# A change to a kernel

A Trainium2 kernel in raw Bass. Each change is traced through the code before it is run; then its result is given, and at the end why.

## The inputs

From the reference program:

~~~python
kernel_name = 'mk_vit_tower_postln_d1_tok_img768_r4_eac02f'
~~~

The reference program's inputs, by name, type and shape:

~~~text
x: float32 [16, 96, 96, 3]
L0_tok_W: float32 [768, 192]
L0_tok_b: float32 [192]
L0_attn_w_qkv: float32 [2304, 192]
L0_attn_w_out: float32 [192, 768]
L0_attn_b_out: float32 [192]
L0_attn_scale: float32 [12]
L0_ffn_Wr: float32 [192, 8]
L0_ffn_br: float32 [8]
L0_ffn_Wgu: float32 [8, 192, 384]
L0_ffn_bgu: float32 [8, 384]
L0_ffn_Wd: float32 [8, 192, 192]
L0_ffn_bd: float32 [8, 192]
~~~

## The kernel

This version passes the check below. Parts that the changes do not touch are left out, as marked.

~~~python
import math
import concourse.bass as bass
from concourse import mybir
from contextlib import ExitStack
D = 192
DA, DB = 128, 64
PD, NC = 768, 6
B, SEQ = 16, 36
T = B * SEQ
TH = T // 2
H, DH = 12, 64
NP = H // 2
E, FI = 8, 192
NPAIR = E // 2
NT = 3 * NPAIR
IMG = 3
GRP = IMG * SEQ
SIZES = [GRP] * (B // IMG) + [SEQ * (B % IMG)] * (B % IMG > 0)
OFFS = [GRP * g for g in range(len(SIZES))]
NG = len(SIZES)
NU = 2 * NG
BANK = 512
HB = 3
LN_EPS, NORM_EPS = 1e-5, 1e-8
ALPHA, LIMIT = 1.702, 7.0
GLU_LIMIT = LIMIT / (1.0 + math.exp(-ALPHA * LIMIT))
MASKED = -2.0 ** 126
C_TOKB, C_BOUT, C_SCALE, C_BR, C_BGU, C_IOTA, C_WR, C_BD = 0, 2, 4, 10, 18, 42, 50, 66
C_SMALL = C_BD + D
TD = 96
LAST_LO = 2 * NT - 2
NACT = 6
XW = T + 2 * 128
STG = 6
STGW = 768
def vit_layer(nc, xw_in, w_qkv_a, w_qkv_b, w_out, w_gu_a, w_gu_b, w_down, small, out):
    f32, f32r, bf16, u32 = mybir.dt.float32, mybir.dt.float32r, mybir.dt.bfloat16, mybir.dt.uint32
    ALU = mybir.AluOpType
    ACT = mybir.ActivationFunctionType
    X = mybir.AxisListType.X
    ctx = ExitStack()
    with ctx:
        def sb(name, shape, dt=f32):
            return ctx.enter_context(nc.sbuf_tensor(name, shape, dt))
        def sem(name):
            return ctx.enter_context(nc.semaphore(name))
        def f(ap):
            return ap.bitcast(f32)
# ... lines 49 to 55 left out
        h1T = reg_r[:, 8064:8064 + 3 * T].rearrange("p (k n) -> p k n", k=3)
# ... lines 57 to 59 left out
        V = reg_x[:, 0:NG * PD].rearrange("p (g n) -> p g n", g=NG)
# ... lines 61 to 63 left out
        upw = reg_q[:, 1152:2304].rearrange("p (s n) -> p s n", s=4)
# ... lines 65 to 72 left out
        PT = reg_p[:, 12 * GRP:24 * GRP].rearrange("p (k n) -> p k n", k=2)
        wout = sb("wout", [128, NP, D])
        sm = sb("sm", [128, C_SMALL])
# ... lines 76 to 82 left out
        h1 = sb("h1", [128, 2, D])
        w2T = sb("w2T", [128, T], f32r)
# ... lines 85 to 89 left out
        ident = sb("ident", [128, 128])
# ... lines 91 to 93 left out
        onehot = sb("onehot", [128, E * 128], f32r)
# ... lines 95 to 101 left out
        bup1 = sb("bup1", [128, NT])
# ... lines 103 to 113 left out
        lg = sb("lg", [128, 8])
# ... lines 115 to 119 left out
        w2 = sb("w2", [128, 128])
        ps = ctx.enter_context(nc.psum_tensor("ps", [128, 8, BANK], f32))
        def halves(bank):
            return ps[:, bank:bank + 2, 0:TH]
        def two(ap):
            return ap.rearrange("p (a n) -> p a n", a=2)
# ... lines 126 to 147 left out
        P_GU = [(6, 7), (8, 9), (11, 12), (14, 15)]
        P_WD = [10, 13, 16]
# ... lines 150 to 154 left out
        def raw_piece(k):
            return stage[:, k % STG, :]
        def arrival(k):
            return s_piece[k], 16 * len(pieces[k])
        def gu_place(s):
            return (s + 3) % NPAIR
        def piece_dst(k):
            if k < 6:
                return wqkv[:, k // 2, k % 2]
            s = [i for i in range(NPAIR) if k in P_GU[i]][0]
            return wgu[:, gu_place(s), P_GU[s].index(k)]
        def lo_done(k):
            return (s_wlod, k + 1) if k < 2 else (s_wlop, w_count(k))
        def w_count(k):
            return k - 1 + sum(1 for i in P_WD if i <= k)
# ... lines 170 to 172 left out
        def slot_read(use):
            n = uses.index(use)
            if n < 4:
                return None
            kind, j = uses[n - 4]
            return {"qk": s_raw, "sum": s_root, "v": s_vev}[kind], j + 1
        def s_bank(u):
            return 2 * (u % 2)
        O_BANK, W_COL = 6, HB * GRP
        L_BANK, HT_COL, LG_COL = 7, 0, W_COL + GRP
        ACC = 6
        def place(n):
            return n if n < Z0_AT else n + 1
        Z0_AT = NT + 4
        def e_bank(n):
            return 3 * (place(n) % 2)
        def z_bank(a):
            return 3 * ((Z0_AT if a == 0 else 2 * NT + 1) % 2)
        block = ctx.enter_context(nc.Block())
        @block.sync
        def _(sp):
            for c in range(NC):
                sp.dma_start(xs[:, c], xw_in[c]).then_inc(s_x[c], 16)
                if c == 0:
                    sp.dma_start(sm[:, :], small).then_inc(s_small, 16)
            for k in range(len(pieces)):
                if k >= STG:
                    sp.wait_ge(*lo_done(k - STG))
                for src, p0, p1 in pieces[k]:
                    sp.dma_start(raw_piece(k)[p0:p1, :], src).then_inc(s_piece[k], 16)
                if k == 5:
                    sp.dma_start(wout[:, :, :], w_out).then_inc(s_wo, 16)
            for j in range(6):
                sp.wait_ge(s_res, j + 1)
                sp.dma_start(out[TD * j:TD * j + TD, :], res[0:TD, j, :]).then_inc(s_out, 16)
            sp.wait_ge(s_out, 16 * 6)
        @block.gpsimd
        def _(pool):
# ... lines 211 to 215 left out
            def fill(ap, base, pattern, value, n):
                pool.wait_ge(s_sel, n)
                nc.gpsimd.affine_select(out=ap, in_=ap, compare_op=ALU.not_equal, fill=value, base=base,
                                        pattern=pattern, channel_multiplier=1).then_inc(s_sel, 1)
# ... lines 220 to 245 left out
            def add_square(m):
                pool.wait_ge(s_sq, m + 1)
                if m > 7:
                    pool.wait_ge(s_ssk, m - 7)
                nc.gpsimd.tensor_tensor(ss[:, 1], ss[:, 1], sq[:, m % 3], ALU.add).then_inc(s_ssk, 1)
# ... lines 251 to 254 left out
            def k_norm(g):
                n, o = SIZES[g], OFFS[g]
                kk = qk[:, NP:2 * NP, o:o + n]
                if g == 1:
                    pool.wait_ge(s_r, 2)
                    pool.wait_ge(s_raw, 12)
                nc.gpsimd.tensor_tensor(kk, kk, rnorm[:, 1:2, o:o + n].to_broadcast([128, NP, n]),
                                        ALU.mult).then_inc(s_kn, 1)
            def probs(u):
                n = SIZES[u // 2]
                pool.wait_ge(s_rinv, u + 1)
                pp = Pr[0:n, u % 2, 0:6 * n].rearrange("p (h j) -> p h j", h=6)
                nc.gpsimd.tensor_tensor(pp, pp, rinv[0:n, u % 2, :].unsqueeze(2).to_broadcast([n, 6, n]),
                                        ALU.mult).then_inc(s_p, 1)
            def root(g, n, ve, done):
                pool.wait_ge(ve, g + 1)
                nc.gpsimd.tensor_tensor(rstd[0:n, :], var_e[0:n, :], half[0:n, :], ALU.pow).then_inc(done, 1)
            def gap_exp(g):
                n = SIZES[g]
                pool.wait_ge(s_gap, g + 1)
                nc.gpsimd.tensor_tensor(rt[0:n, 3:4], euler[0:n, :], rt[0:n, 2:3], ALU.pow).then_inc(s_egap, 1)
            def z_root(a):
                pool.wait_ge(s_zve, a + 1)
                nc.gpsimd.tensor_tensor(zrstd[0:TD, a, :], zvar[0:TD, a, :], half[0:TD, :].to_broadcast([TD, 3]),
                                        ALU.pow).then_inc(s_zrstd, 1)
            def act_lo(n):
                pool.wait_ge(s_ahi, n + 1)
                nc.gpsimd.tensor_tensor(acts[:, n % NACT, 1], act_f[:, n % 4], f(acts[:, n % NACT, 0]),
                                        ALU.subtract).then_inc(s_alo, 1)
# ... lines 284 to 298 left out
            w_lo(16)
            root(4, SIZES[4], s_ve, s_rstd)
            gap_exp(3)
            act_lo(0)
            act_lo(1)
            root(5, SIZES[5], s_ve, s_rstd)
            gap_exp(4)
            act_lo(2)
            gap_exp(5)
            for n in range(3, LAST_LO):
                act_lo(n)
                if n == NT + 8:
                    z_root(0)
            z_root(1)
        @block.scalar
        def _(act):
            def x_hi(c):
                act.wait_ge(s_x[c], 16)
                nc.scalar.activation(xw[:, c, 0, :], xs[:, c, :], ACT.Copy).then_inc(s_xhi, 1)
            def w_hi(k):
                act.wait_ge(*arrival(k))
                raw = raw_piece(k)
                if k in P_WD:
                    c = 4 * P_WD.index(k)
                    dst = wd[:, c:c + 4, 0:D]
                    raw = raw.rearrange("p (c n) -> p c n", c=4)
                else:
                    dst = piece_dst(k)[:, 0, :]
                    if k >= 8:
                        act.wait_ge(s_v, NG)
                nc.scalar.activation(dst, raw, ACT.Copy).then_inc(s_whi, 1)
            act.wait_ge(s_small, 16)
            nc.scalar.activation(small_hi[:, :], sm[:, C_WR:C_SMALL], ACT.Copy).then_inc(s_smhi, 1)
# ... lines 332 to 339 left out
            def h_bias(t):
                act.wait_ge(s_htlo, t + 1)
                act.wait_ge(s_smprep, 4)
                nc.scalar.activation(two(hb[:, t]), halves(4 + 2 * t), ACT.Identity,
                                     bias=tbo[:, t:t + 1]).then_inc(s_hb, 1)
            h_bias(0)
            h_bias(1)
            def square(m):
                act.wait_ge(s_qk, m + 1)
                if 4 <= m % NP:
                    act.wait_ge(s_ssk if m >= NP else s_ssq, m % NP - 3)
                elif m > NP:
                    act.wait_ge(s_ssq, 5)
                dst = ss[:, m // NP] if m % NP == 0 else sq[:, m % 3]
                nc.scalar.activation(two(dst), halves(slot["qk", m]), ACT.Square).then_inc(s_sq, 1)
            def root(t):
                act.wait_ge(s_fold, t + 1)
                nc.scalar.activation(two(rnorm[:, t]), halves(slot["sum", t]), ACT.Sqrt).then_inc(s_root, 1)
            def first_root(t):
                act.wait_ge(s_rec0, t + 1)
                nc.scalar.activation(rnorm[:, t, 0:GRP], rnorm[:, t, 0:GRP], ACT.Sqrt).then_inc(s_r0, 1)
            def norm_ln(t):
                act.wait_ge(s_root, t + 1)
                nc.scalar.activation(rnorm[:, t, GRP:T], rnorm[:, t, GRP:T], ACT.Ln, bias=small_eps[:, :])\
                    .then_inc(s_nln, 1)
            def norm_exp(t):
                act.wait_ge(s_nln, t + 1)
                nc.scalar.activation(rnorm[:, t, GRP:T], rnorm[:, t, GRP:T], ACT.Exp, scale=-0.5).then_inc(s_r, 1)
            def v_evac(g):
                n = SIZES[g]
                act.wait_ge(s_v, g + 1)
                act.wait_ge(s_vev, g)
                nc.scalar.activation(V[0:n, g].rearrange("p (a n) -> p a n", a=2),
                                     ps[0:n, slot["v", g]:slot["v", g] + 2, 0:PD // 2], ACT.Copy).then_inc(s_vev, 1)
# ... lines 374 to 390 left out
            def exps(u):
                n = SIZES[u // 2]
                act.wait_ge(s_sub, u + 1)
                if u >= 2:
                    act.wait_ge(s_pt, u - 1)
                b = s_bank(u)
                nc.scalar.activation(Pr[0:n, u % 2, 0:6 * n].rearrange("p (b n) -> p b n", b=2),
                                     ps[0:n, b:b + 2, 0:HB * n], ACT.Exp).then_inc(s_e, 1)
            def pt_evac(u):
                n = SIZES[u // 2]
                act.wait_ge(s_pt, u + 1)
                if u >= 2:
                    act.wait_ge(s_pv, u - 1)
                nc.scalar.activation(PT[0:n, u % 2, 0:6 * n].rearrange("p (b n) -> p b n", b=2),
                                     ps[0:n, 4:6, 0:HB * n], ACT.Copy).then_inc(s_ptev, 1)
            def o_evac(u):
                g, j = divmod(u, 2)
                n = SIZES[g]
                act.wait_ge(s_pv, u + 1)
                if g >= 2:
                    act.wait_ge(s_op, g - 1)
                nc.scalar.activation(oT[:, g % 2, 3 * j:3 * j + 3, 0:n],
                                     ps[:, O_BANK, 0:HB * n].rearrange("p (m n) -> p m n", m=3), ACT.Copy)\
                    .then_inc(s_oev, 1)
            def h1_evac(g):
                n, o = SIZES[g], OFFS[g]
                act.wait_ge(s_ht, g + 1)
                nc.scalar.activation(h1T[:, 0:2, o:o + n],
                                     ps[:, O_BANK, HT_COL:HT_COL + 2 * n].rearrange("p (k n) -> p k n", k=2),
                                     ACT.Copy).then_inc(s_h1hi, 1)
            def choose(g):
                n = SIZES[g]
                iota = sm[0:n, C_IOTA:C_IOTA + 8]
                act.wait_ge(s_idx, g + 1)
                if g >= 1:
                    act.wait_ge(s_w2, 2 * g)
                for j in range(2):
                    nc.scalar.activation(far[0:n, j, :], iota, ACT.Abs, bias=rt[0:n, j:j + 1], scale=-1.0)\
                        .then_inc(s_far, 1)
                act.wait_ge(s_p1, g + 1)
                nc.scalar.activation(p2[0:n, :], rt[0:n, 4:6], ACT.Copy, scale=rt[0:n, 3:4]).then_inc(s_p2, 1)
                act.wait_ge(s_far, 2 * g + 2)
                act.wait_ge(s_p2, g + 1)
                if g >= 1:
                    act.wait_ge(s_wt, g)
                for j, prob in enumerate((rt[0:n, 4:6], p2[0:n, :])):
                    nc.scalar.activation(w2[0:n, 0:64].rearrange("p (a e) -> p a e", a=2)[:, :, 8 * j:8 * j + 8],
                                         far[0:n, j:j + 1, :].to_broadcast([n, 2, 8]), ACT.Relu,
                                         bias=prob[:, 0:1], scale=prob[:, 1:2]).then_inc(s_w2, 1)
            def w2_hi(g):
                n, o = SIZES[g], OFFS[g]
                act.wait_ge(s_wt, g + 1)
                act.wait_ge(s_lgm, min(g + 2, NG))
                nc.scalar.activation(w2T[:, o:o + n], ps[:, O_BANK, W_COL:W_COL + n], ACT.Copy).then_inc(s_w2hi, 1)
            def expert(n):
                c = n % NT
                cg = C_BGU + 6 * (c // 3) + c % 3
                act.wait_ge(s_gm, n + 1)
                if n >= 4:
                    act.wait_ge(s_act, n - 3)
                nc.scalar.activation(glu[:, n % 4], ps[:, e_bank(n), 0:TH], ACT.Gelu_apprx_sigmoid,
                                     bias=sm[:, cg:cg + 1]).then_inc(s_glu, 1)
            def act_hi(n):
                act.wait_ge(s_act, n + 1)
                if n >= NACT:
                    act.wait_ge(s_dn, n - NACT + 1)
                nc.scalar.activation(acts[:, n % NACT, 0], act_f[:, n % 4], ACT.Copy).then_inc(s_ahi, 1)
            def z_scale(i):
                act.wait_ge(s_zrstd, 1)
                act.wait_ge(s_znb, 1)
                nc.scalar.activation(res[0:TD, i, :], zs[0:TD, i, :], ACT.Identity, bias=znb[0:TD, i:i + 1],
                                     scale=zrstd[0:TD, 0, i:i + 1]).then_inc(s_res, 1)
            def z_copy(a):
                act.wait_ge(s_dn, NT * (a + 1))
                if a == 1:
                    act.wait_ge(s_zt, 1)
                nc.scalar.activation(zT[:, 0], ps[:, ACC, 0:TH], ACT.Copy).then_inc(s_z, 1)
            def z_evac():
                act.wait_ge(s_zt, 1)
                nc.scalar.activation(zs[0:TD, 0:2, :], ps[0:TD, z_bank(0), 0:2 * D].rearrange("p (i n) -> p i n", i=2),
                                     ACT.Copy).then_inc(s_zs, 1)
                nc.scalar.activation(zs[0:TD, 2, :], ps[0:TD, z_bank(0) + 1, 0:D], ACT.Copy).then_inc(s_zs, 1)
# ... lines 473 to 487 left out
                    w_hi(k + 5)
            o_evac(10)
            pt_evac(11)
            w2_hi(2)
            expert(0)
            o_evac(11)
            choose(3)
            expert(1)
            act_hi(0)
            h1_evac(4)
            expert(2)
            act_hi(1)
            w2_hi(3)
            expert(3)
            act_hi(2)
            choose(4)
            h1_evac(5)
            expert(4)
            act_hi(3)
            w2_hi(4)
            expert(5)
            act_hi(4)
            choose(5)
            expert(6)
            act_hi(5)
            w2_hi(5)
            for n in range(7, 2 * NT):
                expert(n)
                act_hi(n - 1)
                if n == NT + 3:
                    z_copy(0)
                if n == NT + 4:
                    z_evac()
                if n == 2 * NT - 2:
                    for i in range(3):
                        z_scale(i)
            act_hi(2 * NT - 1)
            z_copy(1)
        @block.vector
        def _(dve):
            def x_lo(c):
                dve.wait_ge(s_x[c], 16)
                dve.wait_ge(s_xhi, c)
                nc.vector.tensor_tensor(xw[:, c, 1, :], xs[:, c, :], f(xw[:, c, 0, :]), ALU.subtract).then_inc(s_xlo, 1)
            def w_lo(k):
                dve.wait_ge(*arrival(k))
                dve.wait_ge(s_whi, k + 1)
                dst = piece_dst(k)
                nc.vector.tensor_tensor(dst[:, 1, :], raw_piece(k), f(dst[:, 0, :]), ALU.subtract).then_inc(s_wlod, 1)
            nc.vector.memset(small_eps[:, :], NORM_EPS)
            dve.wait_ge(s_small, 16)
            nc.vector.reciprocal(inv_scale[:, :], sm[:, C_SCALE:C_SCALE + NP]).then_inc(s_smprep, 1)
            nc.vector.tensor_scalar_add(bup1[:, :], sm[:, C_BGU:C_BGU + 2 * NT].rearrange(
                "p (s u k) -> p s u k", s=NPAIR, u=2)[:, :, 1], 1.0).then_inc(s_smprep, 1)
# ... lines 542 to 564 left out
            def raw(m):
                dve.wait_ge(s_sq, m + 1)
                if m < NP:
                    nc.vector.tensor_scalar(two(qk[:, m]), halves(slot["qk", m]), inv_scale[:, m:m + 1], None,
                                            ALU.mult).then_inc(s_raw, 1)
                else:
                    nc.vector.tensor_copy(two(qk[:, m]), halves(slot["qk", m])).then_inc(s_raw, 1)
            def add_square(m):
                if m > 1:
                    dve.wait_ge(s_ssq, m - 1)
                nc.vector.tensor_tensor(ss[:, 0], ss[:, 0], sq[:, m % 3], ALU.add).then_inc(s_ssq, 1)
            def first_norm(t):
                dve.wait_ge(s_root, t + 1)
                nc.vector.tensor_scalar_add(rnorm[:, t, 0:GRP], rnorm[:, t, 0:GRP], NORM_EPS).then_inc(s_eps0, 1)
                dve.wait_ge(s_eps0, t + 1)
                nc.vector.reciprocal(rnorm[:, t, 0:GRP], rnorm[:, t, 0:GRP]).then_inc(s_rec0, 1)
# ... lines 581 to 590 left out
            def v_evac(g):
                n = SIZES[g]
                dve.wait_ge(s_v, g + 1)
                if g == NG - 1:
                    dve.wait_ge(s_vev, g)
                nc.vector.tensor_copy(V[0:n, g].rearrange("p (a n) -> p a n", a=2),
                                      ps[0:n, slot["v", g]:slot["v", g] + 2, 0:PD // 2]).then_inc(s_vev, 1)
            def first_k():
                kk = qk[:, NP:2 * NP, 0:GRP]
                dve.wait_ge(s_r0, 2)
                dve.wait_ge(s_raw, 12)
                nc.vector.tensor_tensor(kk, kk, rnorm[:, 1:2, 0:GRP].to_broadcast([128, NP, GRP]),
                                        ALU.mult).then_inc(s_kn0, 1)
# ... lines 604 to 636 left out
            def statistics(g, src, st_done, mv_done, ve_done):
                n = src.shape[0]
                nc.vector.bn_stats(stats[0:n, :], src).then_inc(st_done, 1)
                dve.wait_ge(st_done, g + 1)
                nc.vector.bn_aggr(mv[0:n, :], stats[0:n, :]).then_inc(mv_done, 1)
                dve.wait_ge(mv_done, g + 1)
                nc.vector.tensor_scalar_add(var_e[0:n, :], mv[0:n, 1:2], LN_EPS).then_inc(ve_done, 1)
            def ln1_stats(g):
                n = SIZES[g]
                dve.wait_ge(s_op, g + 1)
                if g >= 1:
                    dve.wait_ge(s_h1, g)
                statistics(g, ps[0:n, L_BANK, 0:D], s_st, s_mv, s_ve)
            def ln1(g):
                n = SIZES[g]
                dve.wait_ge(s_rstd, g + 1)
                if g >= 2:
                    dve.wait_ge(s_ht, g - 1)
                nc.vector.tensor_scalar(h1[0:n, g % 2, 0:D], ps[0:n, L_BANK, 0:D], mv[0:n, 0:1], rstd[0:n, 0:1],
                                        ALU.subtract, ALU.mult).then_inc(s_h1, 1)
            def h1_lo(g):
                n, o = SIZES[g], OFFS[g]
                dve.wait_ge(s_h1hi, g + 1)
                nc.vector.tensor_tensor(h1T[:, 2, o:o + n], ps[:, O_BANK, HT_COL:HT_COL + n], f(h1T[:, 0, o:o + n]),
                                        ALU.subtract).then_inc(s_h1lo, 1)
                nc.vector.tensor_tensor(h1T[up, 1, o:o + n], ps[up, O_BANK, HT_COL + n:HT_COL + 2 * n],
                                        f(h1T[up, 1, o:o + n]), ALU.subtract).then_inc(s_h1lo, 1)
            def router_top(g):
                n = SIZES[g]
                dve.wait_ge(s_lgm, g + 1)
                if g >= 1:
                    dve.wait_ge(s_w2hi, g)
                    dve.wait_ge(s_w2, 2 * g)
                nc.vector.tensor_tensor(lg[0:n, :], ps[0:n, O_BANK, LG_COL:LG_COL + 8], sm[0:n, C_BR:C_BR + 8],
                                        ALU.add).then_inc(s_lg, 1)
                if g >= 1:
                    w2_lo(g - 1)
                dve.wait_ge(s_lg, g + 1)
                nc.vector.max(top[0:n, :], lg[0:n, :]).then_inc(s_top, 1)
                dve.wait_ge(s_top, g + 1)
                nc.vector.tensor_scalar(rt[0:n, 2:3], top[0:n, 1:2], top[0:n, 0:1], None, ALU.subtract)\
                    .then_inc(s_gap, 1)
                nc.vector.max_index(top_i[0:n, :], top[0:n, :], lg[0:n, :]).then_inc(s_ti, 1)
                dve.wait_ge(s_ti, g + 1)
                nc.vector.tensor_copy(rt[0:n, 0:2], top_i[0:n, 0:2]).then_inc(s_idx, 1)
            def router_weights(g):
                n = SIZES[g]
                dve.wait_ge(s_egap, g + 1)
                nc.vector.tensor_scalar(rt[0:n, 6:7], rt[0:n, 3:4], 1.0, None, ALU.add).then_inc(s_rs, 1)
                nc.vector.tensor_scalar(rt[0:n, 7:8], rt[0:n, 3:4], -1.0, -1.0, ALU.mult, ALU.add).then_inc(s_rs, 1)
                dve.wait_ge(s_rs, 2 * g + 2)
                nc.vector.reciprocal(rt[0:n, 4:6], rt[0:n, 6:8]).then_inc(s_p1, 1)
            def w2_lo(g):
                n, o = SIZES[g], OFFS[g]
                dve.wait_ge(s_w2hi, g + 1)
                nc.vector.tensor_tensor(w2T[32:48, o:o + n], ps[32:48, O_BANK, W_COL:W_COL + n],
                                        f(w2T[32:48, o:o + n]), ALU.subtract).then_inc(s_w2lo, 1)
            def expert_in(n):
                c = n % NT
                b = e_bank(n)
                dve.wait_ge(s_um, n + 1)
                if n >= 4:
                    dve.wait_ge(s_act, n - 3)
                nc.vector.tensor_scalar(upw[:, n % 4], ps[:, b + 1, 0:TH], bup1[:, c:c + 1], LIMIT + 1,
                                        ALU.add, ALU.min).then_inc(s_u, 1)
                if n >= 1:
                    expert_act(n - 1)
                dve.wait_ge(s_bm, n + 1)
                dve.wait_ge(s_u, n + 1)
                nc.vector.scalar_tensor_tensor(out=upw[:, n % 4], in0=upw[:, n % 4], scalar=1.0 - LIMIT,
                                               in1=ps[:, b + 2, 0:TH], op0=ALU.max, op1=ALU.mult).then_inc(s_b, 1)
            def expert_act(n):
                dve.wait_ge(s_glu, n + 1)
                dve.wait_ge(s_b, n + 1)
                if n >= 4:
                    dve.wait_ge(s_alo, min(n - 3, LAST_LO))
                nc.vector.scalar_tensor_tensor(out=act_f[:, n % 4], in0=glu[:, n % 4], scalar=GLU_LIMIT,
                                               in1=upw[:, n % 4], op0=ALU.min, op1=ALU.mult).then_inc(s_act, 1)
            def act_lo(n):
                dve.wait_ge(s_ahi, n + 1)
                nc.vector.tensor_tensor(acts[:, n % NACT, 1], act_f[:, n % 4], f(acts[:, n % NACT, 0]),
                                        ALU.subtract).then_inc(s_alod, 1)
            def z_tail(a):
                dve.wait_ge(s_dn, NT * (a + 1))
                if a == 1:
                    dve.wait_ge(s_zt, 1)
                nc.vector.tensor_copy(zT[:, 1], ps[:, ACC + 1, 0:TH]).then_inc(s_zd, 1)
            def z_tile(a, i):
                if a == 0:
                    return zs[0:TD, i, :]
                return ps[0:TD, z_bank(1) + i // 2, D * (i % 2):D * (i % 2) + D]
            def ln2_stats(a, i):
                if a == 0:
                    dve.wait_ge(s_zs, 2)
                else:
                    dve.wait_ge(s_zt, 2)
                nc.vector.bn_stats(zstats[0:TD, i, :], z_tile(a, i)).then_inc(s_zst, 1)
                dve.wait_ge(s_zst, 3 * a + i + 1)
                nc.vector.bn_aggr(zmv[0:TD, a, i, :], zstats[0:TD, i, :]).then_inc(s_zmv, 1)
            def ln2_var(a):
                dve.wait_ge(s_zmv, 3 * a + 3)
                nc.vector.tensor_scalar_add(zvar[0:TD, a, :], zmv[0:TD, a, :, 1], LN_EPS).then_inc(s_zve, 1)
            def ln2_scale(a):
                dve.wait_ge(s_zrstd, a + 1)
                dve.wait_ge(s_res, 3)
                for i in range(3):
                    nc.vector.tensor_scalar(res[0:TD, 3 * a + i, :], z_tile(a, i), zmv[0:TD, a, i, 0:1],
                                            zrstd[0:TD, a, i:i + 1], ALU.subtract, ALU.mult).then_inc(s_res, 1)
# ... lines 745 to 761 left out
                    router_weights(k // 2 - 3)
                if k >= 5 and k % 2 == 1:
                    h1_lo(k // 2 - 2)
            ln1_stats(4)
            router_top(3)
            ln1(4)
            expert_in(0)
            router_weights(3)
            expert_in(1)
            h1_lo(4)
            expert_in(2)
            ln1_stats(5)
            ln1(5)
            router_top(4)
            expert_in(3)
            router_weights(4)
            h1_lo(5)
            expert_in(4)
            router_top(5)
            expert_in(5)
            router_weights(5)
            expert_in(6)
            for n in range(7, 2 * NT):
                expert_in(n)
                if n == 7:
                    w2_lo(5)
                if n == NT + 3:
                    z_tail(0)
# ... lines 790 to 792 left out
                    ln2_var(0)
                if n == NT + 10:
                    dve.wait_ge(s_zrstd, 1)
                    nc.vector.scalar_tensor_tensor(out=znb[0:TD, :], in0=zmv[0:TD, 0, :, 0], scalar=-1.0,
                                                   in1=zrstd[0:TD, 0, :], op0=ALU.mult, op1=ALU.mult).then_inc(s_znb, 1)
            act_lo(2 * NT - 2)
            expert_act(2 * NT - 1)
            act_lo(2 * NT - 1)
            z_tail(1)
            for i in range(3):
                ln2_stats(1, i)
            ln2_var(1)
            ln2_scale(1)
        @block.tensor
        def _(pe):
            mm = nc.tensor.matmul
            def keep_warm(n):
                for _ in range(n):
                    mm(ps[:, 3, :], filler[:, 0:128], filler[:, :], start=True, stop=True)
# ... lines 812 to 831 left out
            def wide(bank, w_a, w_b, x, a):
                cols = slice(TH * a, TH * a + TH)
                out_ap = ps[:, bank, 0:TH]
                mm(out_ap, w_a(0), x[:, 0, cols], start=True, stop=False)
                mm(out_ap, w_a(1), x[:, 0, cols], start=False, stop=False)
                mm(out_ap, w_a(0), x[:, 2, cols], start=False, stop=False)
                mm(out_ap, w_b(0), x[:, 1, cols], start=False, stop=False)
                return mm(out_ap, w_b(1), x[:, 1, cols], start=False, stop=True)
# ... lines 840 to 871 left out
            def norm_sum(t):
                pe.wait_ge(s_sel, 9)
                pe.wait_ge(s_ssk if t else s_ssq, 5)
                pe.wait_ge(*slot_read(("sum", t)))
                for a in range(2):
                    last = mm(ps[:, slot["sum", t] + a, 0:TH], fold[:, :], ss[:, t, TH * a:TH * a + TH],
                              start=True, stop=True)
                last.then_inc(s_fold, 1)
# ... lines 880 to 940 left out
            def p_transpose(u):
                n = SIZES[u // 2]
                if u == 0:
                    pe.wait_ge(s_vev, NG - 1)
                else:
                    pe.wait_ge(s_ptev, u)
                pe.wait_ge(s_p, u + 1)
                for i in range(2):
                    for m in range(3):
                        last = nc.tensor.transpose(ps[0:n, 4 + i, m * n:(m + 1) * n],
                                                   Pr[0:n, u % 2, (3 * i + m) * n:(3 * i + m + 1) * n], ident[0:n, 0:n])
                last.then_inc(s_pt, 1)
            def weighted(u):
                g, j = divmod(u, 2)
                n = SIZES[g]
                pe.wait_ge(s_ptev, u + 1)
                if u == 0:
                    pe.wait_ge(s_vev, NG)
                else:
                    pe.wait_ge(s_oev, u)
                if u >= 4 and u % 2 == 0:
                    pe.wait_ge(s_h1lo, u - 2)
                if u >= 7 and u % 2 == 1:
                    pe.wait_ge(s_w2lo, (u - 5) // 2)
                if u >= 5 and u % 2 == 1:
                    pe.wait_ge(s_lg, (u - 3) // 2)
                for m in range(3):
                    for i in range(2):
                        c = 128 * (3 * j + m) + 64 * i
                        last = mm(ps[64 * i:64 * i + 64, O_BANK, m * n:(m + 1) * n], V[0:n, g, c:c + 64],
                                  PT[0:n, u % 2, (3 * i + m) * n:(3 * i + m + 1) * n], start=True, stop=True)
                last.then_inc(s_pv, 1)
            def project(g):
                n, o = SIZES[g], OFFS[g]
                pe.wait_ge(s_oev, 2 * g + 2)
                if g == 0:
                    pe.wait_ge(s_wo, 16)
                    pe.wait_ge(s_hb, 2)
                else:
                    pe.wait_ge(s_h1, g)
                tok = slice(o, o + n)
                for m in range(NP):
                    mm(ps[0:n, L_BANK, 0:D], oT[:, g % 2, m, 0:n], wout[:, m, :], start=(m == 0), stop=False,
                       skip_group_check=True)
                mm(ps[0:n, L_BANK, 0:DA], hb[:, 0, tok], ident[:, :], start=False, stop=False, skip_group_check=True)
                mm(ps[0:n, L_BANK, DA:D], hb[:, 1, tok], ident[:, 0:DB], start=False, stop=True,
                   skip_group_check=True).then_inc(s_op, 1)
            def h1_transpose(g):
                n = SIZES[g]
                pe.wait_ge(s_oev, min(2 * g + 4, NU))
                if g >= 1:
                    pe.wait_ge(s_lg, g)
                if g >= 2:
                    pe.wait_ge(s_w2lo, g - 1)
                pe.wait_ge(s_h1, g + 1)
                nc.tensor.transpose(ps[:, O_BANK, HT_COL:HT_COL + n], h1[0:n, g % 2, 0:DA], ident[0:n, 0:n])
                for i in range(2):
                    last = mm(ps[64 * i:64 * i + 64, O_BANK, HT_COL + n:HT_COL + 2 * n], h1[0:n, g % 2, DA:D],
                              ident[0:n, 0:n], start=True, stop=True, skip_group_check=True)
                last.then_inc(s_ht, 1)
            def logits(g):
                n, o = SIZES[g], OFFS[g]
                tok = slice(o, o + n)
                pe.wait_ge(s_h1lo, 2 * (g + 1))
                pe.wait_ge(s_oev, min(2 * g + 5, NU))
                out_ap = ps[0:n, O_BANK, LG_COL:LG_COL + 8]
                a_hi, a_lo, b_hi, b_lo = small_hi[:, 0:8], small_lo[:, 0:8], small_hi[:, 8:16], small_lo[:, 8:16]
                mm(out_ap, h1T[:, 0, tok], a_hi, start=True, stop=False, skip_group_check=True)
                mm(out_ap, h1T[:, 0, tok], a_lo, start=False, stop=False, skip_group_check=True)
                mm(out_ap, h1T[:, 2, tok], a_hi, start=False, stop=False, skip_group_check=True)
                mm(out_ap, h1T[:, 1, tok], b_hi, start=False, stop=False, skip_group_check=True)
                mm(out_ap, h1T[:, 1, tok], b_lo, start=False, stop=True, skip_group_check=True).then_inc(s_lgm, 1)
            def w_transpose(g):
                n = SIZES[g]
                pe.wait_ge(s_w2, 2 * g + 2)
                pe.wait_ge(s_oev, min(2 * g + 7, NU))
                pe.wait_ge(s_h1lo, 2 * min(g + 2, NG))
                if g >= 1:
                    pe.wait_ge(s_w2lo, g)
                pe.wait_ge(s_lg, g + 1)
                nc.tensor.transpose(ps[:, O_BANK, W_COL:W_COL + n], w2[0:n, :], ident[0:n, 0:n]).then_inc(s_wt, 1)
            def expert(n):
                a, c = divmod(n, NT)
                s, k = divmod(c, 3)
                cols = slice(TH * a, TH * a + TH)
                b = e_bank(n)
                if n == 0:
                    pe.wait_ge(s_e, NU)
                    pe.wait_ge(s_h1lo, 6)
                    pe.wait_ge(s_w2lo, 3)
                if n == 1:
                    pe.wait_ge(s_ptev, NU)
                if n == NT:
                    pe.wait_ge(s_h1lo, 2 * NG)
                if a == 0 and k == 0:
                    pe.wait_ge(*lo_done(P_GU[s][1]))
                back = [q for q in range(2 * NT) if place(q) == place(n) - 2]
                if place(n) - 2 == Z0_AT:
                    pe.wait_ge(s_zs, 2)
                for u in range(2):
                    if back:
                        pe.wait_ge((s_glu, s_u)[u], back[0] + 1)
                    part = slice(384 * u + 128 * k, 384 * u + 128 * k + 128)
                    last = wide(b + u, lambda j: wgu[:, gu_place(s), 0, j, part],
                                lambda j: wgu[:, gu_place(s), 1, j, part], h1T, a)
                    last.then_inc((s_gm, s_um)[u], 1)
                if back:
                    pe.wait_ge(s_b, back[0] + 1)
                if n == NT:
                    pe.wait_ge(s_w2lo, NG)
                first = 256 * s + (0, 128, 64)[k]
                mm(ps[:, b + 2, 0:TH], onehot[:, first:first + 128], w2T[:, cols], start=True, stop=True)\
                    .then_inc(s_bm, 1)
            def residual(a):
                if a == 0:
                    pe.wait_ge(s_oev, NU)
                    pe.wait_ge(s_w2lo, NG)
                    pe.wait_ge(s_lg, NG)
                else:
                    pe.wait_ge(s_z, 1)
                    pe.wait_ge(s_zd, 1)
                cols = slice(TH * a, TH * a + TH)
                mm(ps[:, ACC, 0:TH], ident_r[:, :], h1T[:, 0, cols], start=True, stop=False, skip_group_check=True)
                mm(ps[:, ACC, 0:TH], ident_r[:, :], h1T[:, 2, cols], start=False, stop=False, skip_group_check=True)
                mm(ps[:, ACC + 1, 0:TH], ident_r[:, :], h1T[:, 1, cols], start=True, stop=False, skip_group_check=True)
                for part in (bd_hi, bd_lo):
                    mm(ps[:, ACC, 0:TH], part[:, 0:DA], w2T[:, cols], start=False, stop=False, skip_group_check=True)
                    mm(ps[0:64, ACC + 1, 0:TH], part[:, DA:D], w2T[:, cols], start=False, stop=False,
                       skip_group_check=True)
            def down(n):
                a, c = divmod(n, NT)
                if a == 0 and c % 4 == 0:
                    pe.wait_ge(*lo_done(P_WD[c // 4]))
                pe.wait_ge(*((s_alo, n + 1) if n < LAST_LO else (s_alod, n + 1 - LAST_LO)))
                hi, lo = acts[:, n % NACT, 0], acts[:, n % NACT, 1]
                end = c == NT - 1
                mm(ps[:, ACC, 0:TH], wd[:, c, 0:DA], hi, start=False, stop=False, skip_group_check=True)
                mm(ps[:, ACC, 0:TH], wd[:, c, 256:384], hi, start=False, stop=False, skip_group_check=True)
                mm(ps[:, ACC, 0:TH], wd[:, c, 0:DA], lo, start=False, stop=end, skip_group_check=True)
                mm(ps[:, ACC + 1, 0:TH], wd[:, c, 128:256], hi, start=False, stop=False, skip_group_check=True)
                mm(ps[0:64, ACC + 1, 0:TH], wd[:, c, 128:192], lo, start=False, stop=end, skip_group_check=True)\
                    .then_inc(s_dn, 1)
            def z_tiles(a):
                b = z_bank(a)
                pe.wait_ge(s_z, a + 1)
                pe.wait_ge(s_zd, a + 1)
                if a == 0:
                    pe.wait_ge(s_glu, Z0_AT - 1)
                    pe.wait_ge(s_u, Z0_AT - 1)
                else:
                    pe.wait_ge(s_glu, 2 * NT)
                    pe.wait_ge(s_u, 2 * NT)
                for i in range(3):
                    o = D * (i % 2)
                    tok = slice(TD * i, TD * i + TD)
                    nc.tensor.transpose(ps[0:TD, b + i // 2, o:o + DA], zT[:, 0, tok], ident[:, :])
                    last = mm(ps[0:TD, b + i // 2, o + DA:o + D], zT[:, 1, tok], fold[:, 0:DB], start=True, stop=True)
                last.then_inc(s_zt, 1)
# ... lines 1099 to 1116 left out
                if k >= 3 and k % 2 == 1:
                    project(k // 2 - 1)
            weighted(10)
            p_transpose(11)
            w_transpose(2)
            logits(3)
            expert(0)
            weighted(11)
            expert(1)
            h1_transpose(4)
            project(5)
            expert(2)
            w_transpose(3)
            logits(4)
            expert(3)
            h1_transpose(5)
            expert(4)
            w_transpose(4)
            logits(5)
            expert(5)
            expert(6)
            expert(7)
            w_transpose(5)
            expert(8)
            residual(0)
            for n in range(9, 2 * NT):
                expert(n)
                if n == NT + 4:
                    residual(1)
                    z_tiles(0)
                if n < NT:
                    for j in range(3 * n - 27, 3 * n - 24):
                        down(j)
                elif n > NT:
                    down(n - 4)
            for n in range(2 * NT - 4, 2 * NT):
                down(n)
            z_tiles(1)
def kernel(x, L0_tok_W, L0_tok_b, L0_attn_w_qkv, L0_attn_w_out, L0_attn_b_out, L0_attn_scale, L0_ffn_Wr, L0_ffn_br,
           L0_ffn_Wgu, L0_ffn_bgu, L0_ffn_Wd, L0_ffn_bd):
# ... lines 1157 to 1159 left out
    def arr(a):
        return np.asarray(a)
# ... lines 1162 to 1167 left out
    def tiles(a):
        lead = a.shape[0]
        a = a.reshape(lead, NPAIR, 2, 2, FI)
        full = a[..., :DA].transpose(0, 1, 3, 2, 4).reshape(lead, NPAIR, 2, 2 * DA)
        rest = a[..., DA:].transpose(0, 1, 3, 2, 4).reshape(lead, NPAIR, 2, 2 * DB)
        return np.concatenate([full, rest], axis=3).reshape(lead, NPAIR, 6 * 128)
# ... lines 1174 to 1194 left out
    for name, a in ins.items():
        arrays[name] = np.ascontiguousarray(a)
        aps.append(nc.dram_tensor(name, a.shape, mybir.dt.float32, kind="ExternalInput").ap())
    out = nc.dram_tensor("out", (T, D), mybir.dt.float32, kind="ExternalOutput").ap()
# ... lines 1199 to 1202 left out
~~~

## The check

Each version is built for the chip and then run in the instruction-level simulator with its race detector on. The run must end, and the outputs must be finite and agree with the reference within bounds. A version can fail by a data race, a semaphore race, a deadlock, NaN or inf, wrong values, a read of memory that it has not written, or a refusal by the build. The simulator fills memory that was never written with NaN and refuses most reads of bytes that still belong to an earlier tile. The race detector takes semaphore waits and drains, with what follows from them, as order. Queue order serves between TensorE's matmuls and transposes, except in the row-tile case below; on another engine it does not order a compute instruction's write after an earlier compute instruction's read, whatever the distance. It also counts as data races, when nothing orders them, two engines on one PSUM bank and 32-partition quadrant, reads included; two matmuls from different row tiles of one tiling mode into one bank and quadrant; and two Pool instructions in which different Q7 cores both read or both write the same 16 partitions, the cores being counted from each operand's start partition. A wait on an engine's compute instruction covers its earlier compute instructions. Most reads of SBUF or PSUM bytes last written under another tensor's name are refused, padding included.

## Change 1, to the kernel above

~~~diff
--- before.py
+++ after.py
@@ -180,14 +180,19 @@
             return 2 * (u % 2)
         O_BANK, W_COL = 6, HB * GRP
         L_BANK, HT_COL, LG_COL = 7, 0, W_COL + GRP
-        ACC = 6
+        ACC = 4
+        B_BANK = O_BANK
+        def ht_bank(g):
+            return O_BANK if g < 4 else L_BANK
+        def wt_bank(g):
+            return O_BANK if g < 3 else L_BANK
         def place(n):
             return n if n < Z0_AT else n + 1
         Z0_AT = NT + 4
         def e_bank(n):
-            return 3 * (place(n) % 2)
+            return 2 * (place(n) % 2)
         def z_bank(a):
-            return 3 * ((Z0_AT if a == 0 else 2 * NT + 1) % 2)
+            return 2 * ((Z0_AT if a == 0 else 2 * NT + 1) % 2)
         block = ctx.enter_context(nc.Block())
         @block.sync
         def _(sp):
@@ -302,10 +307,13 @@
             act_lo(0)
             act_lo(1)
             root(5, SIZES[5], s_ve, s_rstd)
+            act_lo(2)
+            act_lo(3)
             gap_exp(4)
-            act_lo(2)
+            act_lo(4)
+            act_lo(5)
             gap_exp(5)
-            for n in range(3, LAST_LO):
+            for n in range(6, LAST_LO):
                 act_lo(n)
                 if n == NT + 8:
                     z_root(0)
@@ -416,7 +424,7 @@
                 n, o = SIZES[g], OFFS[g]
                 act.wait_ge(s_ht, g + 1)
                 nc.scalar.activation(h1T[:, 0:2, o:o + n],
-                                     ps[:, O_BANK, HT_COL:HT_COL + 2 * n].rearrange("p (k n) -> p k n", k=2),
+                                     ps[:, ht_bank(g), HT_COL:HT_COL + 2 * n].rearrange("p (k n) -> p k n", k=2),
                                      ACT.Copy).then_inc(s_h1hi, 1)
             def choose(g):
                 n = SIZES[g]
@@ -441,7 +449,7 @@
                 n, o = SIZES[g], OFFS[g]
                 act.wait_ge(s_wt, g + 1)
                 act.wait_ge(s_lgm, min(g + 2, NG))
-                nc.scalar.activation(w2T[:, o:o + n], ps[:, O_BANK, W_COL:W_COL + n], ACT.Copy).then_inc(s_w2hi, 1)
+                nc.scalar.activation(w2T[:, o:o + n], ps[:, wt_bank(g), W_COL:W_COL + n], ACT.Copy).then_inc(s_w2hi, 1)
             def expert(n):
                 c = n % NT
                 cg = C_BGU + 6 * (c // 3) + c % 3
@@ -491,29 +499,29 @@
             w2_hi(2)
             expert(0)
             o_evac(11)
+            expert(1)
             choose(3)
-            expert(1)
+            h1_evac(4)
             act_hi(0)
-            h1_evac(4)
+            act_hi(1)
             expert(2)
-            act_hi(1)
+            act_hi(2)
+            expert(3)
+            act_hi(3)
             w2_hi(3)
-            expert(3)
-            act_hi(2)
             choose(4)
+            expert(4)
             h1_evac(5)
-            expert(4)
-            act_hi(3)
+            act_hi(4)
+            expert(5)
+            act_hi(5)
             w2_hi(4)
-            expert(5)
-            act_hi(4)
             choose(5)
-            expert(6)
-            act_hi(5)
-            w2_hi(5)
-            for n in range(7, 2 * NT):
+            for n in range(6, 2 * NT):
                 expert(n)
-                act_hi(n - 1)
+                act_hi(n)
+                if n == 7:
+                    w2_hi(5)
                 if n == NT + 3:
                     z_copy(0)
                 if n == NT + 4:
@@ -521,7 +529,6 @@
                 if n == 2 * NT - 2:
                     for i in range(3):
                         z_scale(i)
-            act_hi(2 * NT - 1)
             z_copy(1)
         @block.vector
         def _(dve):
@@ -657,9 +664,9 @@
             def h1_lo(g):
                 n, o = SIZES[g], OFFS[g]
                 dve.wait_ge(s_h1hi, g + 1)
-                nc.vector.tensor_tensor(h1T[:, 2, o:o + n], ps[:, O_BANK, HT_COL:HT_COL + n], f(h1T[:, 0, o:o + n]),
+                nc.vector.tensor_tensor(h1T[:, 2, o:o + n], ps[:, ht_bank(g), HT_COL:HT_COL + n], f(h1T[:, 0, o:o + n]),
                                         ALU.subtract).then_inc(s_h1lo, 1)
-                nc.vector.tensor_tensor(h1T[up, 1, o:o + n], ps[up, O_BANK, HT_COL + n:HT_COL + 2 * n],
+                nc.vector.tensor_tensor(h1T[up, 1, o:o + n], ps[up, ht_bank(g), HT_COL + n:HT_COL + 2 * n],
                                         f(h1T[up, 1, o:o + n]), ALU.subtract).then_inc(s_h1lo, 1)
             def router_top(g):
                 n = SIZES[g]
@@ -667,7 +674,7 @@
                 if g >= 1:
                     dve.wait_ge(s_w2hi, g)
                     dve.wait_ge(s_w2, 2 * g)
-                nc.vector.tensor_tensor(lg[0:n, :], ps[0:n, O_BANK, LG_COL:LG_COL + 8], sm[0:n, C_BR:C_BR + 8],
+                nc.vector.tensor_tensor(lg[0:n, :], ps[0:n, ht_bank(g), LG_COL:LG_COL + 8], sm[0:n, C_BR:C_BR + 8],
                                         ALU.add).then_inc(s_lg, 1)
                 if g >= 1:
                     w2_lo(g - 1)
@@ -689,22 +696,24 @@
             def w2_lo(g):
                 n, o = SIZES[g], OFFS[g]
                 dve.wait_ge(s_w2hi, g + 1)
-                nc.vector.tensor_tensor(w2T[32:48, o:o + n], ps[32:48, O_BANK, W_COL:W_COL + n],
+                nc.vector.tensor_tensor(w2T[32:48, o:o + n], ps[32:48, wt_bank(g), W_COL:W_COL + n],
                                         f(w2T[32:48, o:o + n]), ALU.subtract).then_inc(s_w2lo, 1)
-            def expert_in(n):
+            def up_in(n):
                 c = n % NT
-                b = e_bank(n)
                 dve.wait_ge(s_um, n + 1)
                 if n >= 4:
                     dve.wait_ge(s_act, n - 3)
-                nc.vector.tensor_scalar(upw[:, n % 4], ps[:, b + 1, 0:TH], bup1[:, c:c + 1], LIMIT + 1,
+                nc.vector.tensor_scalar(upw[:, n % 4], ps[:, e_bank(n) + 1, 0:TH], bup1[:, c:c + 1], LIMIT + 1,
                                         ALU.add, ALU.min).then_inc(s_u, 1)
-                if n >= 1:
-                    expert_act(n - 1)
+            def weigh(n):
                 dve.wait_ge(s_bm, n + 1)
                 dve.wait_ge(s_u, n + 1)
                 nc.vector.scalar_tensor_tensor(out=upw[:, n % 4], in0=upw[:, n % 4], scalar=1.0 - LIMIT,
-                                               in1=ps[:, b + 2, 0:TH], op0=ALU.max, op1=ALU.mult).then_inc(s_b, 1)
+                                               in1=ps[:, B_BANK, 0:TH], op0=ALU.max, op1=ALU.mult).then_inc(s_b, 1)
+            def expert_in(n):
+                up_in(n)
+                weigh(n)
+                expert_act(n)
             def expert_act(n):
                 dve.wait_ge(s_glu, n + 1)
                 dve.wait_ge(s_b, n + 1)
@@ -765,22 +774,26 @@
             ln1_stats(4)
             router_top(3)
             ln1(4)
-            expert_in(0)
+            up_in(0)
             router_weights(3)
-            expert_in(1)
+            up_in(1)
+            weigh(0)
+            expert_act(0)
             h1_lo(4)
+            weigh(1)
+            expert_act(1)
+            ln1_stats(5)
             expert_in(2)
-            ln1_stats(5)
             ln1(5)
+            expert_in(3)
             router_top(4)
-            expert_in(3)
+            expert_in(4)
             router_weights(4)
             h1_lo(5)
-            expert_in(4)
+            expert_in(5)
             router_top(5)
-            expert_in(5)
+            expert_in(6)
             router_weights(5)
-            expert_in(6)
             for n in range(7, 2 * NT):
                 expert_in(n)
                 if n == 7:
@@ -796,7 +809,6 @@
                     nc.vector.scalar_tensor_tensor(out=znb[0:TD, :], in0=zmv[0:TD, 0, :, 0], scalar=-1.0,
                                                    in1=zrstd[0:TD, 0, :], op0=ALU.mult, op1=ALU.mult).then_inc(s_znb, 1)
             act_lo(2 * NT - 2)
-            expert_act(2 * NT - 1)
             act_lo(2 * NT - 1)
             z_tail(1)
             for i in range(3):
@@ -978,6 +990,8 @@
                     pe.wait_ge(s_hb, 2)
                 else:
                     pe.wait_ge(s_h1, g)
+                if g == 5:
+                    pe.wait_ge(s_h1lo, 10)
                 tok = slice(o, o + n)
                 for m in range(NP):
                     mm(ps[0:n, L_BANK, 0:D], oT[:, g % 2, m, 0:n], wout[:, m, :], start=(m == 0), stop=False,
@@ -993,9 +1007,9 @@
                 if g >= 2:
                     pe.wait_ge(s_w2lo, g - 1)
                 pe.wait_ge(s_h1, g + 1)
-                nc.tensor.transpose(ps[:, O_BANK, HT_COL:HT_COL + n], h1[0:n, g % 2, 0:DA], ident[0:n, 0:n])
+                nc.tensor.transpose(ps[:, ht_bank(g), HT_COL:HT_COL + n], h1[0:n, g % 2, 0:DA], ident[0:n, 0:n])
                 for i in range(2):
-                    last = mm(ps[64 * i:64 * i + 64, O_BANK, HT_COL + n:HT_COL + 2 * n], h1[0:n, g % 2, DA:D],
+                    last = mm(ps[64 * i:64 * i + 64, ht_bank(g), HT_COL + n:HT_COL + 2 * n], h1[0:n, g % 2, DA:D],
                               ident[0:n, 0:n], start=True, stop=True, skip_group_check=True)
                 last.then_inc(s_ht, 1)
             def logits(g):
@@ -1003,7 +1017,9 @@
                 tok = slice(o, o + n)
                 pe.wait_ge(s_h1lo, 2 * (g + 1))
                 pe.wait_ge(s_oev, min(2 * g + 5, NU))
-                out_ap = ps[0:n, O_BANK, LG_COL:LG_COL + 8]
+                if g >= 4:
+                    pe.wait_ge(s_h1, NG)
+                out_ap = ps[0:n, ht_bank(g), LG_COL:LG_COL + 8]
                 a_hi, a_lo, b_hi, b_lo = small_hi[:, 0:8], small_lo[:, 0:8], small_hi[:, 8:16], small_lo[:, 8:16]
                 mm(out_ap, h1T[:, 0, tok], a_hi, start=True, stop=False, skip_group_check=True)
                 mm(out_ap, h1T[:, 0, tok], a_lo, start=False, stop=False, skip_group_check=True)
@@ -1018,18 +1034,16 @@
                 if g >= 1:
                     pe.wait_ge(s_w2lo, g)
                 pe.wait_ge(s_lg, g + 1)
-                nc.tensor.transpose(ps[:, O_BANK, W_COL:W_COL + n], w2[0:n, :], ident[0:n, 0:n]).then_inc(s_wt, 1)
-            def expert(n):
+                if g >= 3:
+                    pe.wait_ge(s_h1, NG)
+                nc.tensor.transpose(ps[:, wt_bank(g), W_COL:W_COL + n], w2[0:n, :], ident[0:n, 0:n]).then_inc(s_wt, 1)
+            def gate_up(n):
                 a, c = divmod(n, NT)
                 s, k = divmod(c, 3)
-                cols = slice(TH * a, TH * a + TH)
                 b = e_bank(n)
                 if n == 0:
                     pe.wait_ge(s_e, NU)
                     pe.wait_ge(s_h1lo, 6)
-                    pe.wait_ge(s_w2lo, 3)
-                if n == 1:
-                    pe.wait_ge(s_ptev, NU)
                 if n == NT:
                     pe.wait_ge(s_h1lo, 2 * NG)
                 if a == 0 and k == 0:
@@ -1044,19 +1058,29 @@
                     last = wide(b + u, lambda j: wgu[:, gu_place(s), 0, j, part],
                                 lambda j: wgu[:, gu_place(s), 1, j, part], h1T, a)
                     last.then_inc((s_gm, s_um)[u], 1)
-                if back:
-                    pe.wait_ge(s_b, back[0] + 1)
+            def spread(n):
+                a, c = divmod(n, NT)
+                s, k = divmod(c, 3)
+                if n == 0:
+                    pe.wait_ge(s_oev, NU)
+                    pe.wait_ge(s_lg, 4)
+                    pe.wait_ge(s_w2lo, 3)
+                else:
+                    pe.wait_ge(s_b, n)
                 if n == NT:
                     pe.wait_ge(s_w2lo, NG)
                 first = 256 * s + (0, 128, 64)[k]
-                mm(ps[:, b + 2, 0:TH], onehot[:, first:first + 128], w2T[:, cols], start=True, stop=True)\
+                mm(ps[:, B_BANK, 0:TH], onehot[:, first:first + 128], w2T[:, TH * a:TH * a + TH], start=True, stop=True)\
                     .then_inc(s_bm, 1)
+            def expert(n):
+                gate_up(n)
+                spread(n)
             def residual(a):
                 if a == 0:
-                    pe.wait_ge(s_oev, NU)
+                    pe.wait_ge(s_ptev, NU)
+                    pe.wait_ge(s_w2lo, 3)
+                else:
                     pe.wait_ge(s_w2lo, NG)
-                    pe.wait_ge(s_lg, NG)
-                else:
                     pe.wait_ge(s_z, 1)
                     pe.wait_ge(s_zd, 1)
                 cols = slice(TH * a, TH * a + TH)
@@ -1120,34 +1144,39 @@
             p_transpose(11)
             w_transpose(2)
             logits(3)
-            expert(0)
+            gate_up(0)
             weighted(11)
-            expert(1)
+            gate_up(1)
+            spread(0)
             h1_transpose(4)
+            spread(1)
             project(5)
             expert(2)
+            residual(0)
+            expert(3)
+            down(0)
             w_transpose(3)
             logits(4)
-            expert(3)
+            expert(4)
+            down(1)
             h1_transpose(5)
-            expert(4)
+            expert(5)
+            down(2)
             w_transpose(4)
             logits(5)
-            expert(5)
             expert(6)
+            down(3)
             expert(7)
+            down(4)
             w_transpose(5)
-            expert(8)
-            residual(0)
-            for n in range(9, 2 * NT):
+            for n in range(8, 2 * NT):
                 expert(n)
                 if n == NT + 4:
                     residual(1)
                     z_tiles(0)
-                if n < NT:
-                    for j in range(3 * n - 27, 3 * n - 24):
-                        down(j)
-                elif n > NT:
+                if n < NT + 3:
+                    down(n - 3)
+                elif n > NT + 3:
                     down(n - 4)
             for n in range(2 * NT - 4, 2 * NT):
                 down(n)
~~~

### Trace

1. The hunks, in order.
- Banks: `ACC` goes from 6 to 4 and `B_BANK = O_BANK` (6) is new. `ht_bank(g)` is 7 for g >= 4, and `wt_bank(g)` is 7 for g >= 3. `e_bank` and `z_bank` become 0 or 2.
- Pool: `act_lo(2..5)` are spread around `gap_exp(4)` and `gap_exp(5)`, and the loop starts at 6.
- Scalar: `h1_evac` and `w2_hi` use the new bank functions. `act_hi(n)` now follows `expert(n)`, and `choose`, `h1_evac` and `w2_hi` move among them.
- Vector: `h1_lo`, `router_top` and `w2_lo` use the new banks. `expert_in` is split into `up_in`, `weigh` and `expert_act(n)` of the same n. The tail order changes, and the last separate `expert_act` goes.
- Tensor: `project(5)` waits `s_h1lo` 10. `h1_transpose`, `logits` and `w_transpose` change bank, and the last two gain `s_h1` waits. `expert` splits into `gate_up` and `spread`, the waits of `residual` change, and the `down` calls are rescheduled.

2. Constants: SIZES is five times 108 and one 36, so NG = 6 and NU = 12. NT = 12, Z0_AT = 16, LAST_LO = 22, TH = 288. W_COL = 324 and LG_COL = 432, so LG_COL+8 = 440 fits in 512.

3. Do the gate and up banks collide with the scores? `gate_up(0)` writes banks 0 and 1, and `gate_up(1)` banks 2 and 3. `s_bank` is 0 or 2. `pe.wait_ge(s_e, NU)` puts all twelve `exps` reads before both. From n = 2 on, `back` gives waits on `s_glu` and `s_u` of the expert two places before. Closed.

4. Does `spread(0)` overwrite live bytes of bank 6? Its waits are `s_oev` 12, `s_lg` 4 and `s_w2lo` 3. These cover `o_evac(11)`, `router_top(3)` and `w2_lo(2)`. The `h1_lo(3)` reads were waited on by `logits(3)` (`s_h1lo` 8). Later spreads wait `s_b` n, which is `weigh(n-1)`, the only reader left on bank 6. Nothing else uses bank 6 afterwards, since `ht_bank(4)`, `ht_bank(5)` and `wt_bank(3..5)` are 7.

5. Bank 7 in turn. `h1_transpose(4)` waits `s_h1` 5, so `ln1(4)` has read. `project(5)` waits `s_h1lo` 10, so `h1_evac(4)` and `h1_lo(4)` have read. `w_transpose(3)` and `logits(4)` wait `s_h1` 6, so `ln1(5)` has read. `w2_hi(3)` waits `s_lgm` 5, hence it does not run beside the `logits(4)` write. `router_top(4)` waits `s_w2hi` 4, so the two readers do not meet. `h1_transpose(5)` waits `s_lg` 5 and `s_w2lo` 4. These hold.

6. Banks 4 and 5: `residual(0)` waits `s_ptev` 12, the last `pt_evac`. It reads w2T and h1T columns 0:288, inside groups 0 to 2, which end at 324. `s_w2lo` 3 covers w2T and the earlier `s_h1lo` 6 covers h1T.

7. Down schedule: n = 8 gives `down(5)` and n = 14 gives `down(11)`. n = 15 gives none, n = 16 gives `down(12)` and n = 23 gives `down(19)`, then 20 to 23. Each index comes once. `residual(1)` comes at n = 16, before `down(12)` and after `down(11)`. Slots: `act_hi(6)` waits `s_dn` 1, given by `down(0)` after `expert(3)`.

8. Can the start of the tail proceed?
- TensorE: `gate_up(0)`, `weighted(11)`, `gate_up(1)`, `spread(0)`.
- VectorE: `up_in(0)`, `router_weights(3)`, `up_in(1)`, `weigh(0)`, `expert_act(0)`, `h1_lo(4)`.
- ScalarE: `expert(0)`, `o_evac(11)`, `expert(1)`, `choose(3)`, `h1_evac(4)`.

`choose(3)` waits `s_p1` 4, and `router_weights(3)` precedes everything that needs `expert(1)`. `h1_lo(4)` needs `s_h1hi` 5, from `h1_evac(4)`, which needs `s_ht` 5. `h1_transpose(4)` is issued after `spread(0)` and before `spread(1)`. `weigh(1)` follows. No cycle here.

9. Experts 2 and 3. `project(5)` is freed by `h1_lo(4)`. `ln1_stats(5)` gives `s_ve` 6. Pool passes `act_lo(0)` and `act_lo(1)` (`s_ahi` 2 from `act_hi(1)`, ahead of `expert(2)`) and runs `root(5)`. VectorE does `expert_in(2)`, `ln1(5)`, `expert_in(3)`. ScalarE does `expert(2)`, `act_hi(2)`, `expert(3)`, `act_hi(3)`. After this `s_glu` = 4, `s_act` = 4 and `s_p1` = 4.

10. Next, does the move of `expert_act` into its own `expert_in` close a circle around `choose(4)`?
- VectorE's text is now `expert_in(3)`, `router_top(4)`, `expert_in(4)`, `router_weights(4)`.
- ScalarE's text is `act_hi(3)`, `w2_hi(3)`, `choose(4)`, `expert(4)`.

`router_top(4)` runs: `s_lgm` 5 comes from `logits(4)`, `s_w2hi` 4 from `w2_hi(3)` and `s_w2` 8 from `choose(3)`. It gives `s_idx` 5. ScalarE enters `choose(4)`, issues the two `far` activations and meets `act.wait_ge(s_p1, g + 1)`, which is `s_p1` >= 5.

11. Who raises `s_p1` to 5? Only `nc.vector.reciprocal(rt[0:n, 4:6], ...).then_inc(s_p1, 1)` in `router_weights`, once per group. Groups 0 to 3 give 4, so the fifth is `router_weights(4)`. VectorE must first finish `expert_in(4)`.
- `up_in(4)` needs `s_um` 5. TensorE issues `expert(4)` right after `logits(4)`, and its `gate_up` wait is for `s_glu` and `s_u` 3, so this is met.
- `weigh(4)` needs `s_bm` 5. `spread(4)` needs `s_b` 4, which is met.
- `expert_act(4)` has `dve.wait_ge(s_glu, n + 1)`, which is `s_glu` >= 5.

12. Who raises `s_glu` to 5? Only ScalarE's `expert(4)`, textually after `choose(4)`. ScalarE is held at `s_p1` 5 and VectorE at `s_glu` 5. Each engine has its own instruction stream, as the Trainium skill's architecture page states, so neither can pass its wait. Before the change `expert_in(4)` contained only `expert_act(3)`, needing `s_glu` 4, so the placement was free of the circle.

13. Could Pool or TensorE break it? Pool's `gap_exp(4)` supplies `s_egap` 5 but touches neither semaphore. TensorE goes on to `down(1)` and `h1_transpose(5)`, then stalls in `expert(5)` or later. Neither engine increments `s_p1` or `s_glu`.

14. Other places, briefly. The same shape recurs at g = 5: `router_weights(5)` comes after `expert_in(6)`, needing `s_glu` 7, while `choose(5)` precedes ScalarE's `expert(6)`. Buffers in the left-out lines (where `act_f`, `acts` and `oT` lie) are not visible. `expert_act(1)` can now precede `project(5)`, and whether those bytes alias is not shown. The row maxima, scores and `w_lo` are left out and unchanged.

15. Weighing: the printed PSUM accesses in steps 3 to 6 are ordered. The circle between `choose(4)` and `expert_act(4)` holds on every schedule, because it rests on fixed program order and single incrementers. The forecast is a deadlock at `s_p1` 5 against `s_glu` 5, with an unseen alias race as the only rival.

Verdict before the run: it deadlocks (chance of passing: 2 in 100).

### Result

The version deadlocked.

~~~text
DeadlockException: Deadlock detected!
simulate(): machine quiescent with 18 timeline(s) still parked — deadlock:
  core 0 I-1174: parked on SemWait { wait: SyncWait { sync_type: semaphore, id: 196, ant_name: Some("s_glu"), wait_mode: sem_ge_imm, wait_value: Some(5), wait_reg: None }, receive_overhead_ns: 11 }
  core 0 I-2390: parked on SemWait { wait: SyncWait { sync_type: semaphore, id: 189, ant_name: Some("s_w2"), wait_mode: sem_ge_imm, wait_value: Some(10), wait_reg: None }, receive_overhead_ns: 12 }
  core 0 I-283: parked on SemWait { wait: SyncWait { sync_type: semaphore, id: 200, ant_name: Some("s_ahi"), wait_mode: sem_ge_imm, wait_value: Some(5), wait_reg: None }, receive_overhead_ns: 35 }
  core 0 I-624: parked on SemWait { wait: SyncWait { sync_type: semaphore, id: 186, ant_name: Some("s_p1"), wait_mode: sem_ge_imm, wait_value: Some(5), wait_reg: None }, receive_overhead_ns: 8 }
[cut]
~~~

## Trying a fix

Steps 10 to 12 found this fault: I-624 parked on `s_p1` 5 is `choose(4)`, I-1174 parked on `s_glu` 5 is `expert_act(4)`. `router_weights(4)` must precede `expert_in(4)`; step 14's twin at `choose(5)` and `expert_in(6)` is to get the same order. The message is cut.

~~~diff
--- before.py
+++ after.py
@@ -788,11 +788,11 @@
             expert_in(3)
             router_top(4)
+            router_weights(4)
             expert_in(4)
-            router_weights(4)
             h1_lo(5)
             expert_in(5)
             router_top(5)
+            router_weights(5)
             expert_in(6)
-            router_weights(5)
             for n in range(7, 2 * NT):
                 expert_in(n)
~~~

`router_weights(4)` now needs only `s_egap` 5, which Pool gives after `act_lo(3)`. `router_weights(5)` needs `s_egap` 6, after `act_lo(5)` and hence `act_hi(5)`, both ahead of `choose(5)`. Neither needs a later `s_glu`, so both circles open, and no semaphore count changes. The remaining risk is a race that the deadlock hid, likely only through buffer aliases in left-out lines; the printed PSUM order holds through the tail. Chance of passing: 88 in 100.

The patched version passed the check.

The pass confirms that the new order opens both circles and that no race was reported. It does not show either move alone to suffice, and the patched version was not run on a chip. The patch cures the fault. It gives up the expert work between `router_top(g)` and `router_weights(g)` for groups 4 and 5. The try's "must precede `expert_in(4)`" is too strong: the first circle opens if `router_weights(4)` comes anywhere between `router_top(4)` and `expert_act(4)`, or if ScalarE's `expert(4)` comes before `choose(4)`. The forecast's alias risk was a guess at left-out lines.

## Why change 1 failed

A wait may only need an increment that the producing engine can reach without passing a wait that needs, directly or through other engines, something the waiter does only after its own wait. The rule comes from the code's program order and semaphore counts, with the Trainium skill's statement that each engine has its own instruction stream. By that rule a chip would hang too (not run).

The passing base kernel had `router_weights(4)` directly after `expert_in(3)`, which reached only `expert_act(2)` and `s_glu` 3, given before ScalarE entered `choose(4)`.

The trace in hindsight. Steps 10 to 12 decided it. Step 12 gives the wrong reason for the old kernel, though its conclusion is true: "so the placement was free of the circle" rests on `expert_in(4)` needing `s_glu` 4. There `router_weights(4)` stood before `expert_in(4)`, after `expert_in(3)`, so only `s_glu` 3 was needed.

Step 3's "From n = 2 on, `back` gives waits" is false for n = 17: there `back` is empty, and `pe.wait_ge(s_zs, 2)` guards the banks that `z_tiles(0)` wrote. This did not bear on the result.

Step 13's "stalls in `expert(5)` or later" is settled by the message: the stall is in `w_transpose(4)`.

Step 14's second circle is in the code but was never reached in the failing run. The patched version lacks it. Step 14 also left open aliasing in left-out lines. The patched version drew no race report under the same check.

To carry over. When a software pipeline's consumer is moved one trip earlier, such as `expert_act(n)` into its own `expert_in(n)`, recompute the semaphore value each call needs. Then check it against the producer engine's program order at every interleaved side task such as `choose(g)`.
